# A change to a kernel

A Trainium2 kernel in raw Bass for eight cores. Each change is traced through the code before it is run; then its result is given, and at the end why.

## The inputs

From the reference program:

~~~python
kernel_name = 'mk_adj_resnorm_d2_adj_256_c4acf1'
~~~

The reference program's inputs, by name, type and shape, before any split over the cores:

~~~text
x: float32 [128, 128, 256]
adj: float32 [128, 128, 128]
L0_gnn_w_se: float32 [3, 256]
L0_gnn_b_se: float32 [3]
L0_gnn_conv1_w: float32 [256, 256, 1]
L0_gnn_bn1_g: float32 [256]
L0_gnn_bn1_b: float32 [256]
L0_gnn_bn1_m: float32 [256]
L0_gnn_bn1_v: float32 [256]
L0_gnn_conv2_w: float32 [256, 256, 17]
L0_gnn_bn2_g: float32 [256]
L0_gnn_bn2_b: float32 [256]
L0_gnn_bn2_m: float32 [256]
L0_gnn_bn2_v: float32 [256]
L0_gnn_w_msg: float32 [256, 256]
L0_gnn_b_msg: float32 [256]
L0_gnn_w_ih: float32 [768, 512]
L0_gnn_b_ih: float32 [768]
L0_gnn_w_hh: float32 [768, 256]
L0_gnn_b_hh: float32 [768]
L1_gnn_weight: float32 [256, 256]
L1_gnn_bias: float32 [256]
~~~

## The kernel

This version passes the check below. Parts that the changes do not touch are left out, as marked.

~~~python
from collections import namedtuple
from contextlib import ExitStack
import concourse.bass as bass
from concourse import mybir
F32 = mybir.dt.float32
F32R = mybir.dt.float32r
ALU = mybir.AluOpType
ACT = mybir.ActivationFunctionType
CORES = 8
BATCH = 128
P = 128
KT = 2
D = KT * P
GB = 4
# ... lines 15 to 22 left out
NODE_WINDOWS = P // OUTS
WINDOW = OUTS + TAPS - 1
FREQS = WINDOW // 2
FREQ_ROWS = 2 * FREQS
ROWS = P
WINDOWS = NODE_WINDOWS * FREQ_ROWS // ROWS
# ... lines 29 to 46 left out
def wait(engine, semaphore, count):
    if not isinstance(count, int) or count > 0:
        engine.wait_ge(semaphore, count)
def rounded_parts(engine, chain, high, low, value):
    sem, n = chain
    engine.tensor_copy(high, value).then_inc(sem, 1)
    engine.wait_ge(sem, n + 1)
    engine.tensor_tensor(low, value, high.bitcast(F32), ALU.subtract).then_inc(sem, 1)
# ... lines 55 to 78 left out
def layer_tensors(nc):
# ... lines 80 to 82 left out
    plans = (
# ... lines 84 to 90 left out
        {WEIGHTS_FREE: tuple((f"{name}_{part}", shape, F32R) for name, shape in
                             (("w_msg", [P, KT, D]), ("w_1", [P, KT, D]), ("inv", [ROWS, WINDOWS, P]))
                             for part in ("high", "low")),
# ... lines 94 to 109 left out
    for name, shape in (("w_msg_raw", [P, KT, D]), ("w_hh_raw", [P, KT, 3 * D]), ("w_ih_raw", [P, 2 * KT, 3 * D]),
                        ("inv_raw", [ROWS, WINDOWS, P]), ("mean_matrix", [P, P])):
# ... lines 112 to 116 left out
RowsStage = namedtuple("RowsStage", "sync gpsimd scalar vector tensor spectrum sums s_f s_s s_tm s_th s_tl")
def transform_rows_and_taps(nc, *tensors):
    FIRST_STAGE["tensors"] = tensors
def rows_and_taps(nc, ctx, banks, xT, conv1_wT, bn1, identity, row_dft, taps, tap_dft, weights, spectra, w_seT, se_bias, s_nodes):
# ... lines 121 to 124 left out
    def sem(name):
        return ctx.enter_context(nc.semaphore("tr_" + name))
    w_raw = sb("conv1_raw", [P, KT, W_OUT])
    w = [sb(f"conv1_{part}", [P, KT, W_OUT], F32R) for part in ("high", "low")]
    x = [sb(f"x_{i}", [P, KT, 2 * P]) for i in range(2)]
    xp = [[sb(f"x_{part}_{i}", [P, KT, 2 * P], F32R) for part in ("high", "low")] for i in range(2)]
# ... lines 131 to 138 left out
    hp = [[sb(f"h_{part}_{i}", [P, 2, D], F32R, lower) for part in ("high", "low")] for i in range(2)]
    dft_raw = sb("row_dft_raw", [P, COLS // 2], memory=lower)
    dft = [sb(f"row_dft_{part}", [P, COLS // 2], F32R, lower) for part in ("high", "low")]
# ... lines 142 to 172 left out
    def spectrum(act, q, k):
        act.wait_ge(s_f, KT * q + k + 1)
        act.activation(spectra[:, k, :, bass.ts(q, 2 * NODE_WINDOWS)].rearrange("p r (b w) -> p b r w", b=2),
                       sums(k), ACT.Copy).then_inc(s_s, 1)
# ... lines 177 to 180 left out
    def sync(sp):
        def load_x(q):
            if q >= 2:
                sp.wait_ge(s_xl, q - 1)
            cols = slice((q % 2) * 2 * P, (q % 2 + 1) * 2 * P)
            sp.dma_start(x[q % 2][:], xT[q // 2][:, :, cols].rearrange("k p c -> p k c")).then_inc(s_x[q % 2], 16)
        def load_taps(q, first=0):
            if q >= 2:
                sp.wait_ge(s_tm, groups(q - 2)[-1] + 1)
            sp.dma_start(taps_in[q % 2][:, first:len(groups(q))], taps[:, groups(q)[first]:groups(q)[-1] + 1]).then_inc(s_taps[q % 2], 16)
        sp.dma_start(tdft[:], tap_dft).then_inc(s_tdft, 16)
        sp.dma_start(taps_in[0][:, 0:OFIRST], taps[:, 0:OFIRST]).then_inc(s_taps_first, 16)
        sp.dma_start(bn[:, 0:4], bn1).then_inc(s_bn_in, 16)
        sp.dma_start(ident[:], identity).then_inc(s_ident, 16)
        sp.dma_start(w_raw[:, :, 0:D], conv1_wT).then_inc(s_w_in, 16)
        sp.wait_ge(s_pool, 5)
        sp.dma_start(w_raw[:, :, D:D + SE], w_seT.rearrange("(k p) m -> p k m", p=P)[:, :, 0:SE]).then_inc(s_w_in, 16)
        for row in (0, 32):
            sp.dma_start(se_raw[row:row + 1, 0:SE], se_bias[0:SE].rearrange("s o -> o s")).then_inc(s_se_in, 16)
        load_taps(0, OFIRST)
        load_x(0)
        sp.dma_start(dft_raw[:], row_dft).then_inc(s_dft, 16)
# ... lines 203 to 207 left out
    def gpsimd(pool):
# ... lines 209 to 215 left out
        for n, (to, of, other, op) in enumerate(((3, 3, 4, ALU.add), (3, 3, 5, ALU.pow), (0, 0, 3, ALU.mult),
                                                 (2, 2, 0, ALU.mult), (1, 1, 2, ALU.subtract))):
            pool.tensor_tensor(bn[:, to], bn[:, of], bn[:, other], op).then_inc(s_bn, 1)
            pool.wait_ge(s_bn, n + 1)
        for q in range(PAIRS):
            pool.wait_ge(s_xh, q + 1)
            pool.tensor_tensor(xp[q % 2][1][:], x[q % 2][:], xp[q % 2][0][:].bitcast(F32), ALU.subtract).then_inc(s_xl, 1)
    def scalar(act):
        def x_high(q):
# ... lines 225 to 227 left out
            act.activation(xp[q % 2][0][:], x[q % 2][:], ACT.Copy).then_inc(s_xh, 1)
        def taps_high(of):
            for g in of:
                act.wait_ge(s_tm, g + 1)
                act.activation(weights_of(0, g), transformed(g), ACT.Copy).then_inc(s_th, 1)
# ... lines 233 to 243 left out
        for q in range(PAIRS):
# ... lines 245 to 249 left out
            if q + 1 < PAIRS:
                for k in range(KT):
                    spectrum(act, q, k)
    def vector(dve):
        def taps_low(of):
            for g in of:
                dve.wait_ge(s_th, g + 1)
                dve.tensor_tensor(weights_of(1, g), transformed(g), weights_of(0, g).bitcast(F32), ALU.subtract).then_inc(s_tl, 1)
# ... lines 258 to 274 left out
        dve.tensor_tensor(bias[32:64, 0:D], b_bank[32:64, D:2 * D], bias[32:64, 0:D].bitcast(F32), ALU.subtract).then_inc(s_w, 1)
        dve.tensor_tensor(bias[32:64, D:W_OUT], se_raw[32:64, :], bias[32:64, D:W_OUT].bitcast(F32), ALU.subtract).then_inc(s_w, 1)
# ... lines 277 to 285 left out
        def h_low(q):
            for b in range(2 * q, 2 * q + 2):
                dve.wait_ge(s_hh, b + 1)
                dve.tensor_copy(s_nodes[:, b, :], c_banks[b % 3][:, D:W_OUT])
                dve.scalar_tensor_tensor(hp[q % 2][1][:, b % 2, :], c_banks[b % 3][:, 0:D], 0.0,
                                         hp[q % 2][0][:, b % 2, :].bitcast(F32), ALU.max, ALU.subtract).then_inc(s_hl, 1)
# ... lines 292 to 296 left out
    def tensor(pe):
        def conv1(q):
            i = q % 2
            pe.wait_ge(s_xl, q + 1)
            for b in range(2):
                wait(pe, s_hl, 2 * q + b - 2)
# ... lines 303 to 309 left out
        def taps_of(q, of):
            for g in of:
                wait(pe, s_tl, g - TAP_BANKS + 1)
                for k in range(KT):
                    rows = slice(k * FREQ_ROWS, (k + 1) * FREQ_ROWS)
                    mm = nc.tensor.matmul(transformed(g)[:, rows], taps_in[q % 2][:, g - groups(q)[0], k * P:(k + 1) * P],
                                          tdft[:], start=True, stop=True)
                mm.then_inc(s_tm, 1)
        def dft_of(q):
# ... lines 319 to 322 left out
            for k in range(KT):
                if q >= 1:
                    pe.wait_ge(s_s, KT * (q - 1) + k + 1)
                for b in range(2):
                    for n, (l, r) in enumerate(((0, 0), (0, 1), (1, 0))):
                        mm = nc.tensor.matmul(f_banks[k][:, b * D:(b + 1) * D],
                                              hp[i][l][:, b, k * P:(k + 1) * P], dft[r][:], start=n == 0, stop=n == 2)
                mm.then_inc(s_f, 1)
        pe.wait_ge(s_pool, 3)
        for _ in range(WARM_UP):
# ... lines 333 to 337 left out
        for n in range(2 * KT):
            mm = nc.tensor.matmul(b_bank[:, n * P:(n + 1) * P], all_ones[:], diag[:, n * P:(n + 1) * P], start=True, stop=True)
        mm.then_inc(s_bc, 1)
# ... lines 341 to 350 left out
    return RowsStage(sync, gpsimd, scalar, vector, tensor, spectrum, sums, s_f, s_s, s_tm, s_th, s_tl)
def products_and_layers(nc, weights, spectra, ready, work_space, free, xT, adjT, sources, products_f, out):
    with ExitStack() as ctx:
# ... lines 354 to 356 left out
        def sem(name):
            return ctx.enter_context(nc.semaphore("gl_" + name))
        def bank(name):
            return ctx.enter_context(nc.psum_tensor("gl_" + name, [P, COLS], F32))
        def pair(name, shape):
            return [sb(f"{name}_{part}", shape, F32R) for part in ("high", "low")]
        hf_both = [work_space(f"hf_{part}", [P, KT, 4, P], F32R) for part in ("high", "low")]
# ... lines 364 to 367 left out
        s_high, s_low, s_square = (work_space(f"s_{name}", [P, BATCHES, SE]) for name in ("high", "low", "square"))
        norm, norm_high, norm_low = (work_space(f"s_norm{part}", [P, BATCHES]) for part in ("", "_high", "_low"))
        w_msg, w_ih, w_hh, w_1, inv, msgp = ([ready[f"{name}_{part}"] for part in ("high", "low")]
                                             for name in ("w_msg", "w_ih", "w_hh", "w_1", "inv", "msg"))
# ... lines 372 to 374 left out
        xp = [[ready[f"x{i}_{part}"] for part in ("high", "low")] for i in range(2)]
# ... lines 376 to 380 left out
        yf = [sb(f"spectra_in_{j}", [ROWS, 2 * WINDOWS, D]) for j in range(2)]
        yfp = pair("yf", [ROWS, 2 * WINDOWS, D])
# ... lines 383 to 396 left out
        x2 = sb("x2", [P, GB, D])
# ... lines 398 to 411 left out
        msg_sum = [e, a]
        def msg_banks(m):
            return (gate_banks[0], gate_banks[2]) if m == 1 else (work[0], work[1])
        def conv_banks(m):
            return (work[0], work[1]) if m else (work[3], work[4])
# ... lines 417 to 420 left out
        def z_parts(g, k):
# ... lines 422 to 424 left out
            return [(slice(h * half, (h + 1) * half), bank_[:, 0:half]) for h, bank_ in enumerate((gate_banks[2], gate_banks[1]))]
# ... lines 426 to 443 left out
        def yf_parts(m, j):
            place = yfp if j == 0 else nmpp[m % 2 if m else 1]
            return [t[:] if j == 0 else t[:].rearrange("p k (b d) -> p (k b) d", d=D) for t in place]
# ... lines 447 to 459 left out
        s_vec = sem("vectors_loaded")
        s_mean_matrix = sem("mean_matrix_set")
        s_mean = sem("w_1_mean")
        s_centred = sem("w_1_centred")
        s_wh = sem("weights_high")
        s_wl = sem("weights_low")
        s_inv = sem("inverse_split")
        s_chain = sem("vector_chain")
        s_init = sem("constants_ready")
        s_lines = sem("se_lines")
        s_turned = sem("se_lines_turned")
# ... lines 471 to 476 stand in the diff
        for name in ("x_high", "x_low", "yf_high", "yf_low", "xc_sum", "xc", "xc_high", "xc_low", "spread", "e", "a",
                     "a_high", "a_low", "adj_high", "adj_low", "msg_sum", "msg_high", "msg_low", "nmp_part", "nmp_sum", "nmp_high",
                     "nmp_low", "r_tanh", "hn_half", "z_tanh", "rn", "n_in", "n_done", "diff", "zdiff", "nx",
                     "u_done", "stats", "moments", "var", "rstd", "x2", "x2b", "u_high", "u_low",
                     "sup_high", "sup_low", "shift", "yshift", "res_beside", "y", "ystats", "ymoments", "yvar", "yrstd", "res",
                     "pe_msg", "pe_dist", "pe_nmp", "pe_r", "pe_hn", "pe_in", "pe_z",
                     "pe_yf", "conv_nodes", "pe_convT", "pe_uT", "pe_sup", "pe_out"):
            S[name] = sem("q_" + name)
        s_out = sem("out_stored")
        block = ctx.enter_context(nc.Block())
        pieces = [("w_msg", slice(0, KT)), ("w_hh", slice(0, 1)), ("w_hh", slice(1, 2))]
# ... lines 488 to 498 left out
        def split(piece, which):
            name, part = pieces[piece]
            return ready[f"{name}_{which}"][:, part]
# ... lines 502 to 506 left out
        def low_rows(engine, f, done):
            engine.wait_ge(s_hh, f - 1)
            engine.tensor_tensor(hf[f % 2][1], spectra[:, :, 2 * f:2 * f + 2, :], hf[f % 2][0].bitcast(F32), ALU.subtract).then_inc(done, 1)
        def steps(step):
            for g in range(GROUPS + 2):
                step(g, g % 2, g < GROUPS, g + 1 < GROUPS, 0 <= g - 1 < GROUPS, 0 <= g - 2)
        @block.sync
        def _(sp):
            def load_x(m):
                wait(sp, S["u_done"], KT * (m - 1))
                sp.dma_start(x[m % 2][:], xT[m].rearrange("k p c -> p k c")).then_inc(s_x[m % 2], 16)
            def load_adj(m):
# ... lines 519 to 527 stand in the diff
            for name in small:
                sp.dma_start(ready[name][:], sources[name]).then_inc(s_vec, 16)
            sp.dma_start(ready["inv_raw"][:], sources["inverse"]).then_inc(s_inv_in, 16)
            to = products_f.rearrange("b w f r o -> (b w) f r o")
            for f in range(FREQS):
                if f == ROWS_FREE:
                    sp.wait_ge(s_mm, ROWS_FREE)
                    load_x(0)
                if f == FIRST_FREE:
                    sp.wait_ge(s_mm, FIRST_FREE)
                    load_adj(0)
                    load_x(1)
                sp.wait_ge(s_y, 2 * (f + 1))
                sp.dma_start(to[:, f], yf_out[f % Y_BUFFERS][:]).then_inc(stored[f % Y_BUFFERS], 16)
                if f < len(pieces):
                    name, part = pieces[f]
                    src = sources[name].rearrange("(k p) m -> p k m", p=P)[:, part]
                    if f == W_1:
                        sp.wait_ge(s_wl, split_after[W_MSG] + 1)
                    sp.dma_start(raw(f), src).then_inc(s_load[f], 16)
            for i in range(Y_BUFFERS):
                sp.wait_ge(stored[i], 16 * len(range(i, FREQS, Y_BUFFERS)))
# ... lines 550 to 552 left out
            def step(g, i, now, ahead, behind, last):
# ... lines 554 to 559 left out
                if behind:
                    wait(sp, S["adj_low"], g - 1)
                    sp.dma_start(adj_o[:], adjT[g - 1]).then_inc(s_adjo, 16)
                if last:
                    for batches in result_parts(g - 2):
                        cut = slice(batches.start, batches.stop)
                        if g - 2 == GROUPS - 2:
                            sp.wait_ge(S["res_beside"], GB)
                        else:
                            sp.wait_ge(S["res"], GB * min(g - 2, GROUPS - 2) + batches.stop)
                        sp.dma_start(out[bass.ts(g - 2, GB)][cut].rearrange("b n d -> n b d"), res_of(g - 2)[:, cut]).then_inc(s_out, 16)
            steps(step)
            sp.wait_ge(s_out, 16 * (GROUPS + 1))
        @block.gpsimd
        def _(pool):
            def spread_lines(m):
                half, cut = (m * GB) // SE_HALF, slice((m * GB) % SE_HALF, (m * GB) % SE_HALF + GB)
                pool.wait_ge(s_turned_in, 1)
                wait(pool, S["pe_dist"], m)
# ... lines 579 to 582 left out
            for f in range(2, FREQS):
# ... lines 584 to 598 left out
                if f == 7:
                    pool.wait_ge(s_chain, 5)
                    pool.tensor_tensor(bn_raw[:, 1], bn_raw[:, 1], bn_raw[:, 2], ALU.subtract).then_inc(s_chain, 1)
                if f == 8:
                    pool.tensor_tensor(bg[:, 0:2, :], bg_raw[:, 0:2, :], bg_raw[:, 3:5, :], ALU.add).then_inc(s_chain, 1)
                    pool.tensor_scalar(bg[:, 2, :], bg_raw[:, 2, :], 1.0, None, ALU.mult).then_inc(s_chain, 1)
                if f == 9:
                    pool.tensor_scalar(bg[:, 3, :], bg_raw[:, 5, :], 1.0, None, ALU.mult).then_inc(s_chain, 1)
                    pool.wait_ge(s_chain, 9)
                    pool.tensor_scalar(bg[:, 0:2, :], bg[:, 0:2, :], 0.5, None, ALU.mult).then_inc(s_chain, 1)
                    pool.tensor_scalar(bg[:, 3, :], bg[:, 3, :], 0.5, None, ALU.mult).then_inc(s_chain, 1)
                    pool.wait_ge(s_chain, 11)
                if f == FIRST_FREE:
                    spread_lines(0)
            pool.wait_ge(s_mm, FREQS)
# ... lines 614 to 619 stand in the diff
                    pool.wait_ge(S["adj_high"], g)
                    high, low = adj_parts(g - 1)
                    pool.tensor_tensor(low, adj_o[:], high.bitcast(F32), ALU.subtract).then_inc(S["adj_low"], 1)
                def biased_rows():
                    if now:
                        wait(pool, S["y"], 2 * (g - 1))
                    for b in range(GB):
                        pool.wait_ge(S["x2"], GB * (g - 1) + b + 1)
                        pool.tensor_tensor(biased(g - 1)[:, b, :], x2[:, b, :], bl1[:], ALU.add).then_inc(S["x2b"], 1)
                def graph_deviations():
                    norm = graph_norm(g - 2)
                    for part, batches in enumerate(result_parts(g - 2)):
# ... lines 632 to 645 left out
                if last and now:
# ... lines 647 to 649 left out
                if last and not now:
# ... lines 651 to 657 left out
        def _(act):
            def high_rows(f):
                act.wait_ge(s_mm, f - 1)
                act.activation(hf[f % 2][0], spectra[:, :, 2 * f:2 * f + 2, :], ACT.Copy).then_inc(s_hh, 1)
            def x_high(m):
                act.wait_ge(s_x[m % 2], 16 * (m // 2 + 1))
                wait(act, S["pe_z"], KT * (m - 1))
                act.activation(xp[m % 2][0][:], x[m % 2][:], ACT.Copy).then_inc(S["x_high"], 1)
            def messages_high(m):
                for h in range(2):
                    act.wait_ge(S["msg_sum"], KT * m + h + 1)
                    wait(act, S["pe_nmp"], KT * m)
                    act.activation(msgp[0][:, h, :], msg_sum[h][:], ACT.Relu).then_inc(S["msg_high"], 1)
            def exponentials(m):
                act.wait_ge(S["pe_dist"], m + 1)
                act.wait_ge(S["msg_low"], KT * (m + 1))
                act.activation(e[:], work[2][:], ACT.Exp).then_inc(S["e"], 1)
            def neighbours_high(m):
                for k in range(KT):
                    act.wait_ge(S["pe_nmp"], KT * m + k + 1)
                    for h in range(2):
                        act.activation(nmp_of(k, h), nmp_sums(k, h)[:, 1], ACT.Copy).then_inc(S["nmp_part"], 1)
                for k in range(KT):
# ... lines 681 to 693 stand in the diff
            def conv_high(m):
                for k in range(KT):
                    act.wait_ge(S["xc_sum"], KT * m + k + 1)
                    act.activation(xc[:, k, :], xc[:, k, :], ACT.Relu, bias=bn_raw[:, 1, k:k + 1]).then_inc(S["xc"], 1)
                act.wait_ge(S["xc"], KT * (m + 1))
                wait(act, S["pe_z"], KT * (m - 1))
                act.activation(xcp[m % 2][0][:], xc[:], ACT.Copy).then_inc(S["xc_high"], 1)
            rows.scalar(act)
            act.wait_ge(rows.s_s, KT * (PAIRS - 1))
            for f in range(2):
                to, of = first_rows(0, f)
                act.activation(to, of, ACT.Copy).then_inc(s_hh_first, 1)
            for k in range(KT):
                act.wait_ge(rows.s_f, KT * (PAIRS - 1) + k + 1)
                for b in range(2):
                    to, of = last_pair(0, k)
                    act.activation(to[:, b], of[:, b], ACT.Copy).then_inc(s_hh_first, 1)
            for k in range(KT):
                act.wait_ge(s_hl_first, 2 + 2 * (k + 1))
                rows.spectrum(act, PAIRS - 1, k)
            act.wait_ge(rows.s_s, KT * PAIRS)
            for f in range(FREQS):
# ... lines 716 to 718 left out
                wait(act, s_y, 2 * (f - 1))
                parts = slice(1, 2) if f == 0 else slice(0, 2)
                act.activation(b_copy[f % 2][:, parts], b_banks[f % 2][:, parts], ACT.Copy).then_inc(s_b, 1)
                for piece in turns.get(f, ()):
                    if piece == W_1:
                        act.wait_ge(s_centred, KT)
                    else:
                        act.wait_ge(s_load[piece], 16)
                    act.activation(split(piece, "high"), raw(piece), ACT.Copy).then_inc(s_wh, 1)
                if f == FIRST_FREE - 3:
                    x_high(0)
                if f == FIRST_FREE - 1:
                    act.wait_ge(s_turned, 1)
                    act.activation(turned[:].rearrange("p h n -> p (h n)"), work[2][:], ACT.Copy).then_inc(s_turned_in, 1)
                if f == FIRST_FREE + 1:
                    messages_high(0)
                if f == FIRST_FREE + 2:
# ... lines 736 to 743 stand in the diff
            conv_high(0)
            messages_high(1)
            spectra_high(1, 1)
            exponentials(1)
            def step(g, i, now, ahead, behind, last):
                def gate_tanh(k):
                    act.wait_ge(S["pe_r"], KT * g + k + 1)
                    if k == 0:
                        wait(act, S["n_done"], KT * g)
                    act.activation(r[:, k, :], bank_r(g, k)[:], ACT.Tanh, bias=bg[:, 0, k:k + 1], scale=0.5).then_inc(S["r_tanh"], 1)
                def hidden_half(k):
                    act.wait_ge(S["pe_hn"], KT * g + k + 1)
                    wait(act, S["rn"], KT * g + k)
                    act.activation(hn[:], gate_banks[1 + k][:], ACT.Identity, bias=bg[:, 3, k:k + 1], scale=0.5).then_inc(S["hn_half"], 1)
                def candidate(k):
                    act.wait_ge(S["n_in"], KT * g + k + 1)
                    if k == 0:
                        wait(act, S["nx"], KT * g)
                    act.activation(n[:, k, :], r[:, k, :], ACT.Tanh, bias=bg[:, 2, k:k + 1]).then_inc(S["n_done"], 1)
                def u_high(m, k):
                    for part, (cut, _) in enumerate(z_parts(m, k)):
                        act.wait_ge(S["u_done"], KT * m + k + 1 + part)
                        wait(act, S["pe_sup"], m)
                        act.activation(up[0][:, k, cut], u[:, k, cut], ACT.Copy).then_inc(S["u_high"], 1)
                def adj_high():
                    act.wait_ge(s_adjo, 16 * g)
                    wait(act, S["pe_out"], 2 * (g - 1))
                    act.activation(adj_parts(g - 1)[0], adj_o[:], ACT.Copy).then_inc(S["adj_high"], 1)
                def last_adj_high():
                    act.wait_ge(s_adjo, 16 * (g + 1))
                    act.wait_ge(S["pe_z"], KT * g)
                    act.activation(adj_parts(g)[0], adj_o[:], ACT.Copy).then_inc(S["adj_high"], 1)
                def z_tanh(k):
                    if k == 0:
                        wait(act, S["zdiff"], KT * g)
# ... lines 779 to 796 left out
                if ahead and g >= 1:
                    spectra_high(g + 1, 0)
# ... lines 799 to 801 left out
                if ahead:
                    wait(act, S["xc_low"], g + 1)
                    conv_nodes(g + 1, 0)
                    if g >= 1:
                        spectra_high(g + 1, 1)
# ... lines 807 to 819 left out
                if behind and not now:
                    for b in range(GB):
                        if b % 2 == 0:
                            act.wait_ge(S["shift"], b // 2 + 1)
                        act.activation(x2[:, b, :], row_banks(now)[b // 2][:, (b % 2) * D:(b % 2 + 1) * D], ACT.Identity,
                                       bias=shift[:, 0, b:b + 1], scale=rstd[:, 0, b:b + 1]).then_inc(S["x2"], 1)
# ... lines 826 to 843 left out
        def _(dve):
            def se_lines(turn):
# ... lines 846 to 853 left out
                if turn == 1:
# ... lines 855 to 857 left out
                    dve.tensor_tensor(s_low[:], s_, s_high[:], ALU.subtract).then_inc(s_lines, 1)
# ... lines 859 to 866 left out
                if turn == 3:
# ... lines 868 to 870 left out
                    dve.tensor_tensor(norm_low[:], norm[:], norm_high[:], ALU.subtract).then_inc(s_lines, 1)
# ... lines 872 to 880 left out
            def message_sums(m):
                dve.wait_ge(S["pe_msg"], m + 1)
                wait(dve, S["nmp_low"], KT * m)
                for h in range(2):
                    dve.tensor_tensor(msg_sum[h][:].rearrange("p (b d) -> p b d", b=2), msg_banks(m)[h][:].rearrange("p (b d) -> p b d", b=2),
                                      bmsg[:].unsqueeze(1).broadcast_to([P, 2, D]), ALU.add).then_inc(S["msg_sum"], 1)
            def messages_low(m):
                for h in range(2):
                    dve.wait_ge(S["msg_high"], KT * m + h + 1)
                    dve.scalar_tensor_tensor(msgp[1][:, h, :], msg_sum[h][:], 0.0, msgp[0][:, h, :].bitcast(F32), ALU.max, ALU.subtract).then_inc(S["msg_low"], 1)
            def adjacency(m):
# ... lines 892 to 898 left out
                dve.tensor_tensor(ap[1], a[:], ap[0].bitcast(F32), ALU.subtract).then_inc(S["a_low"], 1)
            def neighbours_low(m):
                for k in range(KT):
                    for h in range(2):
                        dve.wait_ge(S["nmp_part"], GB * m + 2 * k + h + 1)
                        dve.tensor_tensor(nmp_of(k, h), nmp_sums(k, h)[:, 0], nmp_of(k, h), ALU.add).then_inc(S["nmp_sum"], 1)
                for k in range(KT):
                    dve.wait_ge(S["nmp_high"], KT * m + k + 1)
                    dve.tensor_tensor(nmpp[m % 2][1][:, k, :], nmp[k][:], nmpp[m % 2][0][:, k, :].bitcast(F32), ALU.subtract).then_inc(S["nmp_low"], 1)
            def x_low(m):
                dve.wait_ge(S["x_high"], m + 1)
                dve.tensor_tensor(xp[m % 2][1][:], x[m % 2][:], xp[m % 2][0][:].bitcast(F32), ALU.subtract).then_inc(S["x_low"], 1)
            def conv_low(m):
# ... lines 912 to 920 stand in the diff
                for k in range(KT):
                    dve.scalar_tensor_tensor(xc[:, k, :], conv_banks(m)[k][:], bn_raw[:, 0, k:k + 1], x[m % 2][:, k, :], ALU.mult, ALU.add).then_inc(S["xc_sum"], 1)
            rows.vector(dve)
            for f in range(2):
                dve.wait_ge(s_hh_first, f + 1)
                (to, of), (high, _) = first_rows(1, f), first_rows(0, f)
                dve.tensor_tensor(to, of, high.bitcast(F32), ALU.subtract).then_inc(s_hl_first, 1)
            for k in range(KT):
                dve.wait_ge(s_hh_first, 2 + 2 * (k + 1))
                (to, of), (high, _) = last_pair(1, k), last_pair(0, k)
                for b in range(2):
                    dve.tensor_tensor(to[:, b], of[:, b], high[:, b].bitcast(F32), ALU.subtract).then_inc(s_hl_first, 1)
            for f in range(FREQS):
# ... lines 934 to 941 left out
                else:
                    dve.tensor_tensor(to[:, 0, :], a_sum[:, 0, :], b_sum[:, 1, :], ALU.subtract).then_inc(s_y, 1)
                    dve.tensor_tensor(to[:, 1, :], a_sum[:, 1, :], b_sum[:, 0, :], ALU.add).then_inc(s_y, 1)
                se_lines(f - 1)
                if f == WEIGHTS_FREE:
                    dve.wait_ge(s_inv_in, 16)
                    rounded_parts(dve, (s_inv, 0), inv[0][:], inv[1][:], ready["inv_raw"][:])
                if f == CENTRE_TURN:
                    dve.wait_ge(s_mean, 1)
                    for k in range(KT):
                        dve.tensor_tensor(raw(W_1)[:, k], raw(W_1)[:, k], mean_bank[:, 0:D], ALU.subtract).then_inc(s_centred, 1)
                    dve.wait_ge(s_centred, KT)
                for piece in turns.get(f, ()):
                    dve.wait_ge(s_wh, split_after[piece] + 1)
                    dve.tensor_tensor(split(piece, "low"), raw(piece), split(piece, "high").bitcast(F32), ALU.subtract).then_inc(s_wl, 1)
                if f == FIRST_FREE - 3:
                    x_low(0)
                if f == FIRST_FREE + 1:
                    message_sums(0)
                    messages_low(0)
                if f == FIRST_FREE + 2:
                    adjacency(0)
# ... lines 964 to 971 stand in the diff
            messages_low(1)
            spectra_low(1, 1)
            adjacency(1)
            def step(g, i, now, ahead, behind, last):
                gate_in = (2, 0)
                def reset_and_sum(k):
                    dve.wait_ge(S["r_tanh"], KT * g + k + 1)
                    dve.wait_ge(S["hn_half"], KT * g + k + 1)
                    dve.scalar_tensor_tensor(r[:, k, :], r[:, k, :], 1.0, hn[:], ALU.add, ALU.mult).then_inc(S["rn"], 1)
                    dve.wait_ge(S["rn"], KT * g + k + 1)
                    dve.wait_ge(S["pe_in"], KT * g + k + 1)
                    dve.tensor_tensor(r[:, k, :], gate_banks[gate_in[k]][:], r[:, k, :], ALU.add).then_inc(S["n_in"], 1)
                def u_low(m, k):
                    for part, (cut, _) in enumerate(z_parts(m, k)):
                        dve.wait_ge(S["u_high"], KT * m + k + 1 + part)
                        dve.tensor_tensor(up[1][:, k, cut], u[:, k, cut], up[0][:, k, cut].bitcast(F32), ALU.subtract).then_inc(S["u_low"], 1)
                def blend(k):
                    dve.wait_ge(S["n_done"], KT * g + k + 1)
                    if k == 0:
                        wait(dve, S["pe_uT"], g)
                        wait(dve, S["u_low"], KT * g)
                    dve.tensor_tensor(u[:, k, :], x[i][:, k, :], n[:, k, :], ALU.subtract).then_inc(S["diff"], 1)
                    dve.tensor_tensor(n[:, k, :], x[i][:, k, :], n[:, k, :], ALU.add).then_inc(S["nx"], 1)
                    for part, (cut, _) in enumerate(z_parts(g, k)):
# ... lines 996 to 1011 left out
                def graph_rows(h):
                    if g - 2 < GROUPS - 1:
                        wait(dve, S["res"], GB * (g - 2))
# ... lines 1015 to 1021 left out
                def results(m):
                    norm = graph_norm(m)
                    if m < GROUPS - 1:
                        wait(dve, s_out, 16 * m)
                    for part, batches in enumerate(result_parts(m)):
                        dve.wait_ge(S["yrstd"], m + 1 + part)
                        for b in batches:
                            dve.tensor_scalar(res_of(m)[:, b, :], y_of(m)[:, b, :], moments[:, norm, b, 0:1], rstd[:, norm, b:b + 1],
                                              ALU.subtract, ALU.mult).then_inc(S["res"], 1)
                def support_low(batches=range(GB)):
                    for b in batches:
                        if b % 2 == 0:
                            dve.wait_ge(S["sup_high"], GB * (g - 1) + b + 2)
                        dve.scalar_tensor_tensor(supp[1][:, b, :], support_of(g - 1, b),
                                                 rstd[:, 0, b:b + 1], supp[0][:, b, :].bitcast(F32),
                                                 ALU.mult, ALU.subtract).then_inc(S["sup_low"], 1)
                if last and now:
# ... lines 1039 to 1041 left out
                if last and not behind:
# ... lines 1043 to 1057 left out
                if behind:
                    if now:
                        u_low(g - 1, 1)
                        dve.wait_ge(S["rstd"], g)
                        wait(dve, S["x2b"], GB * (g - 1))
                        for b in range(GB):
                            dve.tensor_scalar(x2[:, b, :], row_banks(now)[b // 2][:, (b % 2) * D:(b % 2 + 1) * D],
                                              moments[:, 0, b, 0:1], rstd[:, 0, b:b + 1], ALU.subtract, ALU.mult).then_inc(S["x2"], 1)
# ... lines 1066 to 1077 left out
                if ahead and g >= 1:
                    spectra_low(g + 1, 0)
                    message_sums(g + 1)
                    messages_low(g + 1)
                if last and now:
                    results(g - 2)
                if ahead and g >= 1:
                    spectra_low(g + 1, 1)
# ... lines 1086 to 1101 left out
        def _(pe):
            def products(out_, pairs, first=True, last=True):
                calls = [c for l, r_ in pairs for c in ((l[0], r_[0]), (l[0], r_[1]), (l[1], r_[0]))]
                for j, (l, r_) in enumerate(calls):
                    mm = nc.tensor.matmul(out_, l, r_, start=first and j == 0, stop=last and j == len(calls) - 1)
                return mm
# ... lines 1108 to 1111 left out
            def conv_terms(i, m):
                return [(weight(w_ih, k, m), row_parts(xcp[i], k)) for k in range(KT)]
            def neighbour_terms(i, m):
                return [(weight(w_ih, KT + k, m), row_parts(nmpp[i], k)) for k in range(KT)]
            def row_parts(pair_, k):
                return [p[:, k, :] for p in pair_]
            def multiply(f):
# ... lines 1119 to 1121 left out
                wait(pe, s_hh, f - 1)
                wait(pe, s_y, 2 * (f - 1))
                for r_, bank_ in ((0, a_banks[f % 2]), (1, b_banks[f % 2])):
                    parts = slice(r_, r_ + 1) if f == 0 else slice(0, 2)
                    j = 0
                    for l, m in ((0, 0), (0, 1), (1, 0)):
                        if (f, r_, m) == (0, 0, 1):
                            pe.wait_ge(rows.s_tl, OGROUPS)
                        if (r_, l) == (0, 1):
                            if f == 0:
                                pe.wait_ge(s_hl_first, 6)
                            wait(pe, s_hl, f - 1)
                        for k in range(KT):
                            cut = slice(k * FREQ_ROWS + 2 * f + parts.start, k * FREQ_ROWS + 2 * f + parts.stop)
                            mm = nc.tensor.matmul(bank_[:, parts], hf[f % 2][l][:, k, r_, :], weights[m][:, cut, 0:D], start=j == 0, stop=j == 5)
                            j += 1
                mm.then_inc(s_mm, 1)
            def turn_lines():
                pe.wait_ge(s_lines, 20)
                for part, lines in enumerate((left, right)):
                    for half in range(2):
                        mm = nc.tensor.transpose(work[2][:, bass.ts(2 * part + half, P)],
                                                 lines[:, bass.ts(half, SE_HALF), :].rearrange("p b r -> p (b r)"), ident[:])
                mm.then_inc(s_turned, 1)
# ... lines 1146 to 1151 stand in the diff
            def distances(m):
                pe.wait_ge(S["spread"], m + 1)
# ... lines 1154 to 1163 stand in the diff
                    for b in range(GB):
                        at = (b % 2) * D + k * P
                        mm = nc.tensor.transpose(conv_banks(m)[k][:, b * P:(b + 1) * P], xc[:, b // 2, at:at + P], ident[:])
                mm.then_inc(S["pe_convT"], 1)
            def neighbour_sums(m):
                pe.wait_ge(S["a_low"], m + 1)
                pe.wait_ge(S["msg_low"], KT * (m + 1))
                for k in range(KT):
                    for b in range(GB):
                        cols = slice(b * P, (b + 1) * P)
                        d0 = (b % 2) * D + k * P
                        to = nmp_banks[k][b // 2][:, (b % 2) * D:(b % 2 + 1) * D]
                        high, low = [p[:, b // 2, d0:d0 + P] for p in msgp]
                        nc.tensor.matmul(to.rearrange("p (s n) -> p s n", s=2), high, a_parts[:, :, cols], start=True, stop=False)
                        mm = nc.tensor.matmul(to[:, 0:P], low, ap[0][:, cols], start=False, stop=True)
                    mm.then_inc(S["pe_nmp"], 1)
            rows.tensor(pe)
            for f in range(FREQS):
                multiply(f)
                if f == MEAN_TURN:
                    pe.wait_ge(s_load[W_1], 16)
                    pe.wait_ge(s_mean_matrix, 1)
                    for k in range(KT):
                        mm = nc.tensor.matmul(mean_bank[:, 0:D], ready["mean_matrix"][:], raw(W_1)[:, k], start=k == 0, stop=k == KT - 1)
                    mm.then_inc(s_mean, 1)
# ... lines 1189 to 1195 left out
            pe.wait_ge(S["msg_sum"], KT)
            pe.wait_ge(s_wl, split_after[W_HH] + 1)
            products(bank_z(0, 0)[:], x_terms(0, KT), last=False)
# ... lines 1199 to 1204 left out
            products(bank_r(0, 1)[:], x_terms(0, 1), last=False)
            pe.wait_ge(S["msg_sum"], 2 * KT)
            pe.wait_ge(S["nmp_low"], KT)
            pe.wait_ge(s_wl, len(pieces))
            products(bank_r(0, 0)[:], x_terms(0, 0) + neighbour_terms(0, 0), last=False)
# ... lines 1210 to 1212 left out
            products(bank_z(0, 0)[:], neighbour_terms(0, KT)[:1], first=False, last=False)
            turn_conv(0)
            products(bank_z(0, 0)[:], neighbour_terms(0, KT)[1:], first=False, last=False)
            products(gate_banks[1][:], x_terms(0, 2 * KT)).then_inc(S["pe_hn"], 1)
            distances(1)
            products(gate_banks[2][:], neighbour_terms(0, 2 * KT), last=False)
            products(bank_r(0, 1)[:], neighbour_terms(0, 1), first=False, last=False)
            def step(g, i, now, ahead, behind, last):
                def gate_r(k):
                    if k == 0:
                        wait(pe, S["n_in"], KT * g)
                    elif g > 0:
                        pe.wait_ge(S["hn_half"], KT * g + 1)
                    bank_ = bank_r(g, k)[:]
# ... lines 1227 to 1232 stand in the diff
                        pe.wait_ge(S["nmp_low"], KT * (g + 1))
                    if g > 0:
                        mm = products(bank_, neighbour_terms(i, k), first=False)
                    mm.then_inc(S["pe_r"], 1)
                def gate_hn(k):
                    if k == 1:
                        pe.wait_ge(S["n_in"], KT * g + 1)
                    else:
                        wait(pe, S["r_tanh"], KT * g)
                    products(gate_banks[1 + k][:], x_terms(i, 2 * KT + k)).then_inc(S["pe_hn"], 1)
                def gate_in(k):
                    if k == 1:
                        pe.wait_ge(S["z_tanh"], KT * g + 1)
                    else:
                        wait(pe, S["z_tanh"], KT * g)
                    begun = (g, k) == (0, 0)
                    terms = [] if begun else neighbour_terms(i, 2 * KT + k)
                    products(gate_banks[2 * (1 - k)][:], terms + conv_terms(i, 2 * KT + k), first=not begun).then_inc(S["pe_in"], 1)
                def gate_z(k):
# ... lines 1252 to 1256 left out
                    terms = [] if begun else x_terms(i, KT + k) + neighbour_terms(i, KT + k)
                    for cut, sums in z_parts(g, k):
                        cut_terms = [(w, [p[:, cut] for p in r_]) for w, r_ in terms + conv_terms(i, KT + k)]
                        products(sums, cut_terms, first=not begun).then_inc(S["pe_z"], 1)
# ... lines 1261 to 1263 left out
                def graph_sums():
# ... lines 1265 to 1267 left out
                    for b in range(GB):
# ... lines 1269 to 1273 left out
                        mm = products(out_banks[b // 2][:, (b % 2) * D:(b % 2 + 1) * D],
                                      [([p[:, cols] for p in adj_parts(g - 2)], [p[:, b, :] for p in supp])])
                        if b % 2:
                            mm.then_inc(S["pe_out"], 1)
                def last_rows():
                    halves = result_parts(g - 1)
                    def turn(part):
                        for k in range(KT):
                            pe.wait_ge(S["u_done"], KT * (g - 1) + k + 1 + k * part)
                            for b in halves[part]:
                                mm = turn_rows(k, b)
                        mm.then_inc(S["pe_uT"], 1)
                    def support(b, k, parts):
                        for l, w in parts:
                            mm = nc.tensor.matmul(support_of(g - 1, b), up[l][:, k, b * P:(b + 1) * P], w_1[w][:, k, :],
                                                  start=(l, w, k) == (0, 0, 0), stop=(l, k) == (1, KT - 1))
                        return mm
# ... lines 1291 to 1303 left out
                        pe.wait_ge(S["u_high"], KT * g + part)
                        for b in batches:
                            support(b, KT - 1, ((0, 0), (0, 1)))
                    graph_sums()
                    for part, batches in enumerate(halves):
                        pe.wait_ge(S["u_low"], KT * g + part)
                        for b in batches:
                            mm = support(b, KT - 1, ((1, 0),))
                        mm.then_inc(S["pe_sup"], 1)
                if behind and not now:
                    last_rows()
                elif last:
# ... lines 1316 to 1323 stand in the diff
                        pe.wait_ge(S["y"], 2 * (g - 1))
                    else:
                        pe.wait_ge(S["xc_sum"], KT * (g + 1))
                    for b in range(GB):
                        for k in range(KT):
                            mm = turn_rows(k, b)
                    mm.then_inc(S["pe_uT"], 1)
                if now:
# ... lines 1332 to 1338 stand in the diff
                if ahead:
                    if g >= 1:
                        pe.wait_ge(S["msg_sum"], KT * (g + 2))
                    else:
                        pe.wait_ge(S["z_tanh"], 1)
                    transform_back(g + 1, 0)
                if ahead and g >= 1:
                    distances(g + 1)
                if behind and now:
                    pe.wait_ge(S["u_low"], KT * g)
                    for b in range(GB):
                        mm = products(support_of(g - 1, b),
                                      [([p[:, k, b * P:(b + 1) * P] for p in up], [p[:, k, :] for p in w_1]) for k in range(KT)])
                    mm.then_inc(S["pe_sup"], 1)
# ... lines 1353 to 1356 left out
                if now:
                    gate_hn(1)
# ... lines 1359 to 1367 left out
def _fourier_constants():
# ... lines 1369 to 1371 left out
        both = np.stack([np.cos(angle), sign * np.sin(angle)], axis=2)
# ... lines 1373 to 1384 left out
    inverse = np.zeros((WINDOWS, NODE_WINDOWS // WINDOWS, FREQ_ROWS, P))
    for w in range(NODE_WINDOWS):
        v, part = divmod(w, NODE_WINDOWS // WINDOWS)
        inverse[v, part, :, w * OUTS:(w + 1) * OUTS] = waves(np.arange(OUTS), -1).T * weight[:, None] / WINDOW
    return {"tap_dft": tap_dft.reshape(P, -1).astype(np.float32),
            "row_dft": row_dft.reshape(P, -1).astype(np.float32),
            "inverse_dft": inverse.reshape(WINDOWS, ROWS, P).transpose(1, 0, 2).astype(np.float32)}
# ... lines 1392 to 1433 left out
def kernel(**inputs):
# ... lines 1435 to 1446 left out
    weights = [blocks(f"taps_spectrum_{part}", [P, KT * FREQ_ROWS, OPAD], F32R) for part in ("high", "low")]
# ... lines 1448 to 1457 left out
~~~

## The check

Each version is built for the chip and then run in the instruction-level simulator with its race detector on. The run must end, and the outputs must be finite and agree with the reference within bounds. A version can fail by a data race, a semaphore race, a deadlock, NaN or inf, wrong values, a read of memory that it has not written, or a refusal by the build. The simulator fills memory that was never written with NaN and refuses most reads of bytes that still belong to an earlier tile. The race detector takes semaphore waits and drains, with what follows from them, as order. Queue order serves between TensorE's matmuls and transposes, except in the row-tile case below; on another engine it does not order a compute instruction's write after an earlier compute instruction's read, whatever the distance. It also counts as data races, when nothing orders them, two engines on one PSUM bank and 32-partition quadrant, reads included; two matmuls from different row tiles of one tiling mode into one bank and quadrant; and two Pool instructions in which different Q7 cores both read or both write the same 16 partitions, the cores being counted from each operand's start partition. A wait on an engine's compute instruction covers its earlier compute instructions. Most reads of SBUF or PSUM bytes last written under another tensor's name are refused, padding included.

## Change 1, to the kernel above

~~~diff
--- before.py
+++ after.py
@@ -471,6 +471,8 @@
         s_turned_in = sem("se_lines_copied")
         s_x = [sem(f"x_loaded_{i}") for i in range(2)]
         s_yf = [sem(f"spectra_loaded_{j}") for j in range(2)]
+        s_yf_first = [[sem(f"first_spectra_loaded_{j}_{v}") for v in range(WINDOWS)] for j in range(2)]
+        s_yfh_first, s_yfl_first = sem("first_spectra_high"), sem("first_spectra_low")
         s_adj = sem("adj_loaded")
         s_adjo = sem("adj_o_loaded")
         S = {}
@@ -519,9 +521,16 @@
                 wait(sp, S["a"], m)
                 sp.dma_start(adj[:], adjT[m]).then_inc(s_adj, 16)
             def load_spectra(m, j):
-                wait(sp, S["yf_low"], 2 * (m - 1) + j + 1)
+                if m == 1:
+                    sp.wait_ge(s_yfl_first, WINDOWS * (j + 1))
+                elif m > 1:
+                    sp.wait_ge(S["yf_low"], 2 * (m - 2) + j + 1)
                 spectrum = products_f[bass.ts(2 * m + j, 2)].rearrange("b (v w) f r o -> (w f r) (b v) o", v=WINDOWS)
-                sp.dma_start(yf[j][:], spectrum).then_inc(s_yf[j], 16)
+                if m == 0:
+                    for v in range(WINDOWS):
+                        sp.dma_start(yf[j][:, v::WINDOWS, :], spectrum[:, v::WINDOWS, :]).then_inc(s_yf_first[j][v], 16)
+                else:
+                    sp.dma_start(yf[j][:], spectrum).then_inc(s_yf[j], 16)
             rows.sync(sp)
             sp.wait_ge(rows.s_f, KT * PAIRS)
             sp.wait_ge(rows.s_tl, OGROUPS)
@@ -614,6 +623,7 @@
             pool.memset(minus_half[:], -0.5).then_inc(s_init, 1)
             pool.memset(eps[:], EPS).then_inc(s_init, 1)
             pool.wait_ge(s_init, 2)
+            pool.wait_ge(S["msg_sum"], 2 * KT)
             spread_lines(1)
             def step(g, i, now, ahead, behind, last):
                 def adj_low():
@@ -681,13 +691,17 @@
                     act.wait_ge(S["nmp_sum"], GB * m + 2 * (k + 1))
                     act.activation(nmpp[m % 2][0][:, k, :], nmp[k][:], ACT.Copy).then_inc(S["nmp_high"], 1)
             def spectra_high(m, j):
-                act.wait_ge(s_yf[j], 16 * (m + 1))
+                act.wait_ge(s_yf[j], 16 * m)
                 if j == 0:
                     wait(act, S["pe_yf"], 2 * m - 1)
                 else:
                     wait(act, S["pe_yf"], 2 * m)
                     wait(act, S["pe_z"], KT * (m - 1))
                 act.activation(yf_parts(m, j)[0], yf[j][:], ACT.Copy).then_inc(S["yf_high"], 1)
+            def first_spectra_high(j):
+                for v in range(WINDOWS):
+                    act.wait_ge(s_yf_first[j][v], 16)
+                    act.activation(yf_parts(0, j)[0][:, v::WINDOWS, :], yf[j][:, v::WINDOWS, :], ACT.Copy).then_inc(s_yfh_first, 1)
             def conv_nodes(m, j):
                 act.wait_ge(S["pe_yf"], 2 * m + j + 1)
                 act.activation(xc[:, j, :], conv_banks(m)[j][:], ACT.Copy).then_inc(S["conv_nodes"], 1)
@@ -736,8 +750,8 @@
                     exponentials(0)
                     x_high(1)
             neighbours_high(0)
-            spectra_high(0, 0)
-            spectra_high(0, 1)
+            first_spectra_high(0)
+            first_spectra_high(1)
             conv_nodes(0, 0)
             conv_nodes(0, 1)
             spectra_high(1, 0)
@@ -912,9 +926,15 @@
                 dve.wait_ge(S["xc_high"], m + 1)
                 dve.tensor_tensor(xcp[m % 2][1][:], xc[:], xcp[m % 2][0][:].bitcast(F32), ALU.subtract).then_inc(S["xc_low"], 1)
             def spectra_low(m, j):
-                dve.wait_ge(S["yf_high"], 2 * m + j + 1)
+                dve.wait_ge(S["yf_high"], 2 * (m - 1) + j + 1)
                 high, low = yf_parts(m, j)
                 dve.tensor_tensor(low, yf[j][:], high.bitcast(F32), ALU.subtract).then_inc(S["yf_low"], 1)
+            def first_spectra_low(j):
+                high, low = yf_parts(0, j)
+                for v in range(WINDOWS):
+                    dve.wait_ge(s_yfh_first, WINDOWS * j + v + 1)
+                    dve.tensor_tensor(low[:, v::WINDOWS, :], yf[j][:, v::WINDOWS, :], high[:, v::WINDOWS, :].bitcast(F32),
+                                      ALU.subtract).then_inc(s_yfl_first, 1)
             def conv_sums(m):
                 dve.wait_ge(S["pe_convT"], m + 1)
                 dve.wait_ge(S["x_high"], m + 1)
@@ -964,8 +984,8 @@
             x_low(1)
             neighbours_low(0)
             message_sums(1)
-            spectra_low(0, 0)
-            spectra_low(0, 1)
+            first_spectra_low(0)
+            first_spectra_low(1)
             conv_sums(0)
             spectra_low(1, 0)
             conv_low(0)
@@ -1146,6 +1166,8 @@
             def message(m):
                 pe.wait_ge(S["x_low"], m + 1)
                 for b in range(GB):
+                    if m >= 2 and b % 2 == 0:
+                        pe.wait_ge(S["x2"], GB * (m - 2) + b + 2)
                     to = msg_banks(m)[b // 2][:, (b % 2) * D:(b % 2 + 1) * D]
                     mm = products(to, [([p[:, k, b * P:(b + 1) * P] for p in xp[m % 2]], [p[:, k, :] for p in w_msg]) for k in range(KT)])
                 mm.then_inc(S["pe_msg"], 1)
@@ -1154,10 +1176,15 @@
                 wait(pe, S["e"], m)
                 nc.tensor.matmul(work[2][:], turned[:, (m * GB) // SE_HALF, :], spread[:], start=True, stop=True).then_inc(S["pe_dist"], 1)
             def transform_back(m, j):
-                pe.wait_ge(S["yf_low"], 2 * m + j + 1)
                 parts = [p.rearrange("r (b w) o -> r w b o", w=WINDOWS) for p in yf_parts(m, j)]
-                products(conv_banks(m)[j][:].rearrange("p (b o) -> p b o", b=2),
-                         [([p[:, v, :] for p in inv], [p[:, v] for p in parts]) for v in range(WINDOWS)]).then_inc(S["pe_yf"], 1)
+                if m > 0:
+                    pe.wait_ge(S["yf_low"], 2 * (m - 1) + j + 1)
+                for v in range(WINDOWS):
+                    if m == 0:
+                        pe.wait_ge(s_yfl_first, WINDOWS * j + v + 1)
+                    mm = products(conv_banks(m)[j][:].rearrange("p (b o) -> p b o", b=2), [([p[:, v, :] for p in inv], [p[:, v] for p in parts])],
+                                  first=v == 0, last=v == WINDOWS - 1)
+                mm.then_inc(S["pe_yf"], 1)
             def turn_conv(m):
                 pe.wait_ge(S["conv_nodes"], 2 * (m + 1))
                 for k in range(KT):
@@ -1227,6 +1254,8 @@
                     if g > 0:
                         products(bank_, x_terms(i, k), last=False)
                     if k == 0:
+                        if g > 0:
+                            gate_hn(0)
                         pe.wait_ge(S["xc_low"], g + 1)
                     mm = products(bank_, conv_terms(i, k), first=False, last=g == 0)
                     if k == 0:
@@ -1316,8 +1345,6 @@
                     graph_sums()
                 if now:
                     gate_r(0)
-                    if g >= 1:
-                        gate_hn(0)
                 if behind and now:
                     pe.wait_ge(S["u_done"], KT * g)
                     if last:
@@ -1332,7 +1359,6 @@
                     gate_in(0)
                     gate_z(0)
                 if ahead and g >= 1:
-                    pe.wait_ge(S["x2"], GB * g)
                     message(g + 1)
                 if now:
                     gate_r(1)
~~~

### Trace

1. The diff, in order.
   - Semaphores: `s_yf_first[j][v]`, `s_yfh_first` and `s_yfl_first` are added.
   - `load_spectra`: group 0 loads by window `v`. The waits for m=1 and m>1 are renumbered.
   - Pool waits for `msg_sum` 2*KT before `spread_lines(1)`.
   - ACT: `spectra_high` waits for 16*m, and `first_spectra_high` is new.
   - DVE: `spectra_low` is renumbered, and `first_spectra_low` is new.
   - PE `message`: `x2` waits per half, replacing the single `x2` wait before the call.
   - PE `transform_back`: a loop over `v`.
   - PE `gate_r(0)`: `gate_hn(0)` moves ahead of the `xc_low` and `nmp_low` waits for g>0.

2. Sizes. `hf` has P = 128 columns for 16 batches per core, so NODE_WINDOWS = 8. `row_dft` has 256 columns, so FREQ_ROWS = 32 and WINDOWS = 2. GROUPS = 4. `yf[j]` is [128, 4, 256], and `v::2` picks entries v and v+2, the two batches of window v. The DRAM side `(b v)` is sliced identically, giving [128, 2, 256] on both sides. The high and low views also have four entries: `nmpp[1]` turned by `p (k b) d` steps by 256 throughout. All operands are SBUF with legal dtypes, and the two slices together write every byte.

3. Are the loads counted correctly? Each `s_yf_first[j][v]` receives one DMA of 16, so a wait for 16 cannot be met by the other half. ACT raises `s_yfh_first` to 1, 2, 3, 4 for (0,0), (0,1), (1,0), (1,1). DVE waits for `WINDOWS * j + v + 1`, the same numbers, and raises `s_yfl_first` in that order. The reload for m=1 waits for 2, then 4. Each low follows its high, so both readers of `yf[j]` are finished.

4. Later groups. `s_yf[j]` now reaches 16 at m=1, 32 at m=2 and 48 at m=3, matching `16 * m`. `yf_low` is 1, 2 for m=1; the m=2 load waits for j+1, and m=3 waits for 2+j+1. `transform_back(1, 0)` waits for 1 and `transform_back(3, 1)` for 6, the last increment. `spectra_high(1, 0)` overwrites `yfp` after `pe_yf` 1, which follows PE's wait for `s_yfl_first` 2. The numbering holds on the printed lines.

5. Does the loop break accumulation? For v=0, `first=True, last=False`; for v=1, `first=False, last=True`. There are three matmuls each, so one start at the first and one stop at the sixth. The Trainium skill's PSUM page has the first matmul clear the bits and later ones add. For m=0 the wait for 1 already covers ACT's and DVE's earlier instructions, so banks `work[3]`, `work[4]` are guarded as before.

6. Can the Pool wait hang? `msg_sum` 4 needs `message(1)`, and PE itself waits for `msg_sum` 2*KT before `distances(1)`, which needs `spread` 2. So `message(1)` precedes any need for Pool's second spread, and no printed edge runs back from it. No cycle appears.

7. The split `x2` wait. At g=1, m=2: b=0 waits for 2 and b=2 for 4; at g=2, for 6 and 8. `x2` reads `row_banks(now)[b // 2]`, and `message` writes `msg_banks(m)[b // 2]`, half for half. If `row_banks` is `work[0]`, `work[1]`, each bank is free when written. Its definition is left out, but the `xc_sum` wait before `turn_rows` points to those banks.

8. The moved `gate_hn(0)`. It writes `gate_banks[1]`. Its own wait is `wait(pe, S["r_tanh"], KT * g)`, and before it `gate_r(0)` waits for `n_in` KT*g. Formerly it also stood behind `pe.wait_ge(S["nmp_low"], KT * (g + 1))`. At g=1 that was 4, meaning the neighbour sums of group 1 had been read out. Now it precedes both that wait and `xc_low` 2. The question is whether `gate_banks[1]` is also a neighbour-sum bank.

9. `nmp_banks` is defined in lines left out, so count banks. There are three gate banks and `work[0..4]`, eight in all. `neighbour_sums` needs four: k=0,1 times b//2=0,1. In the prelude `message(1)` holds `gate_banks[0]` and `[2]`, and `message_sums(1)` reads them only after `nmp_low` KT. `bank_z(0, 0)` and `bank_r(0, 1)` are opened before PE's `nmp_low` wait and stay open. That is 2 + 2 + 4 = 8 banks, if they all overlap.

10. Which bank remains? `gate_banks[1]` is filled by `products(gate_banks[1][:], x_terms(0, 2 * KT))` while `bank_z(0, 0)` and `bank_r(0, 1)` still await terms, so it is neither of them. It is therefore likely one of the four neighbour banks. This fits `bank_z(0, 0)` starting only after `msg_sum` KT, when `work[0]` is released. The names carry no group index, so the same bank would serve groups 1 to 3.

11. Does another wait cover the readers? `nmp_part` is an ACT read and `nmp_sum` a DVE read of those sums. `neighbour_sums(g)` can write `gate_banks[1]` only after gate r(1) of g-1 was read, so its readers run after the `r_tanh` that reaches KT*g, and that wait cannot cover them. `n_in` KT*g belongs to group g-1. It could cover them only if DVE and ACT placed the neighbour reads before it, in lines left out. `turn_conv(g)` waits for `conv_nodes`. The borrowing of `nmpp[m % 2]` by `yf_parts(m, 1)` for m>0 means `neighbours_high(m)` writes that buffer after `pe_yf`, suggesting it follows `conv_nodes`.

12. At g=1, PE can then start the hn matmuls in `gate_banks[1]` while ACT or DVE reads neighbour sums there. The Trainium skill's PSUM page says TensorE writing while another engine reads one bank and quadrant is an error that hardware does not arbitrate. The detector would report it even without overlap in time, because nothing printed orders the pair.

13. Weighing. The spectra renumbering, window split, Pool wait and `x2` split close, the last subject to hidden bank names. The gate move loses `nmp_low`, and bank counting makes `gate_banks[1]` likely a neighbour bank. The bank list and the end of the previous step are unseen, so this remains a forecast: a PSUM data race in step 1 is the likeliest failure, with no other fault ahead of it.

Verdict before the run: it fails with a data race (chance of passing: 36 in 100).

### Result

The version failed with a data race.

~~~text
PsumBankConflict: PSUM bank conflict (core 0): PE WRITE(gl_gate_1) and the earlier Activation READ(gl_gate_1) both use PSUM bank 1, partitions 0-31, and nothing orders them: the earlier instruction is Activation instruction #163 and engine PE is only synchronized with Activation instructions through #155.
Prior Instruction I-851 : ACT Activation out=[dt.float32@a_64_set+256:[[512, 128], [1, 256]]] in=[dt.float32@gl_gate_1_set+128:[[512, 128], [256, 2], [1, 128]], 0, 1, 0] func=ActivationFunctionType.Copy  update:S[gl_q_nmp_part]++1
Current Instruction I-2768 :  PE Matmult wait:S[gl_q_r_tanh]>=2 out=[dt.float32@gl_gate_1_set:[[512, 128], [1, 512]]] in=[dt.float32r@x1_high_74_set:[[1024, 128], [1, 512]], dt.float32r@w_hh_high_61_set+512:[[1536, 128], [1, 128]]] start_tensor_calc=True stop_tensor_calc=False tile_size=(128, 128) tile_position=(0, 0) 
~~~

## Trying a fix

Steps 8 to 12 found this. `gl_gate_1` is `gate_banks[1]`, the write waiting on `r_tanh` 2 is step 1's moved `gate_hn(0)`, and Activation #163 raises `nmp_part`, beyond PE's #155. `nmp_sum` at `GB * (g + 1)` covers both engines' neighbour reads without restoring the `nmp_low` wait.

~~~diff
--- before.py
+++ after.py
@@ -1256,4 +1256,5 @@
                     if k == 0:
                         if g > 0:
+                            pe.wait_ge(S["nmp_sum"], GB * (g + 1))
                             gate_hn(0)
                         pe.wait_ge(S["xc_low"], g + 1)
~~~

`neighbours_low(m)` raises `nmp_sum` four times per group, each after its `nmp_part`, so 8, 12 and 16 at g=1, 2, 3 close both engines' reads. The later `nmp_low` wait already needed these counts and no PE increment lies between, so no new cycle is expected. The risk is a second fault behind the first: the split `x2` wait rests on hidden `row_banks`, and the earlier hn matmuls meet left-out lines. Chance of passing: 83 in 100.

The patched version passed the check.

The run confirms that the `nmp_sum` wait orders the neighbour reads before `gate_hn(0)`; the patched version was not run on a chip. It cures the fault. The hn products lose their overlap with those reads but stay ahead of the `xc_low` and `nmp_low` waits. "no PE increment lies between" is false: `gate_hn(0)` itself raises `pe_hn` there. The passing kernel raised that after both waits, so no cycle follows.

## Why change 1 failed

The rule is in the message and in the Trainium skill's PSUM page: a TensorE write and a ScalarE read on one bank and quadrant must be ordered. Before the change the whole of `gate_r(0)` stood first, and its `nmp_low` wait covered the group's `nmp_high`, `nmp_sum` and `nmp_part`. On a chip an overlap raises a collision error and spoils the read; how often the two would meet is not run.

The trace in hindsight. The forecast was right, with the true cause. Steps 8 to 12 decided it: the lost `nmp_low` wait, and `gate_banks[1]` as a neighbour-sum bank.

One reason in step 11 is not supported for group 1: it lets `neighbour_sums(1)` into `gate_banks[1]` only after gate r(1) of group 0 was read, while step 10 had found that `bank_r(0, 1)` is not that bank. Its conclusion, that the `r_tanh` wait does not cover the neighbour reads, is borne out by the message.

Step 9 counted banks without the left-out list, and step 11 left open where ACT and DVE placed the neighbour reads. The message settles that the bank is a neighbour-sum bank and that nothing orders the ACT copy before the matmul. It does not name a DVE read of the same bank.

Step 7 rested on the hidden `row_banks`; the patched version keeps that split wait and passes, as it does the window-wise spectra, the Pool wait and the early `gate_hn(0)`. The trace named no second fault, and none showed.

To carry over. When a call that writes a reused PSUM bank moves ahead of a wait, list which accesses of that bank by other engines the wait covered by implication, and check that the waits still standing before the call, its own or earlier ones, cover them too.
